# A change to a kernel

A Trainium2 kernel in Tile for eight cores. Each change is traced through the code before it is run; then its result is given, and at the end why.

## The inputs

From the reference program:

~~~python
kernel_name = 'mk_vit_tower_d1_tok_img768_r4_4aaa94'
~~~

The reference program's inputs, by name, type and shape, before any split over the cores:

~~~text
x: bfloat16 [64, 3, 224, 224]
L0_tok_W: bfloat16 [768, 192]
L0_tok_b: bfloat16 [192]
L0_tok_pos_table: bfloat16 [197, 192]
L0_tok_class_token: bfloat16 [1, 1, 192]
L0_attn_qkv_w: bfloat16 [576, 192]
L0_attn_qkv_b: bfloat16 [576]
L0_attn_proj_w: bfloat16 [192, 192]
L0_attn_proj_b: bfloat16 [192]
L0_ffn_w_router: bfloat16 [8, 192]
L0_ffn_expert_bias: bfloat16 [8]
L0_ffn_Wg: bfloat16 [8, 384, 192]
L0_ffn_Wu: bfloat16 [8, 384, 192]
L0_ffn_Wd: bfloat16 [8, 192, 384]
L0_ffn_sg: bfloat16 [384, 192]
L0_ffn_su: bfloat16 [384, 192]
L0_ffn_sd: bfloat16 [192, 384]
~~~

## The kernel

This version passes the check below.

~~~python
import concourse.bass as bass
import concourse.tile as tile
from concourse import mybir
from concourse.masks import make_identity
from concourse.kernels.custom_comms.mesh import tile_mesh_allgather_device
BF = mybir.dt.bfloat16
FH = mybir.dt.float16
F32 = mybir.dt.float32
I32 = mybir.dt.int32
ACTF = mybir.ActivationFunctionType
OP = mybir.AluOpType
AX = mybir.AxisListType
NB = 8
NP = 4
T = 128
S0 = 70
N = 198
NT = 197
N2 = 2 * N
D = 192
NH = 12
NE = 8
F = 384
THR = 4.52e-5
GROUPS = [[0, 1], [2, 3]]
LAG = 2
BIG = 1e30
HOPS = 2
FILL = 0
ENGS = {mybir.EngineType.PE, mybir.EngineType.Activation}
U32 = mybir.dt.uint32
def input_shard_spec():
    return {"x": (("core_a", "core_b", "hbm"), None, None, None)}
def kernel(tc, ins, outs):
    nc = tc.nc
    out = outs[0]
    cols = [0.0]
    def mm(o, lhsT, rhs, start, stop):
        cols[0] += lhsT.shape[0] / 128 * o.free_size()
        nc.tensor.matmul(o, lhsT, rhs, start=start, stop=stop)
    def tr(o, i, idn):
        cols[0] += i.shape[0] / 128 * idn.shape[-1]
        nc.tensor.transpose(o, i, idn)
    x = ins["x"]
    W = ins["L0_tok_W"]
    qkv_w = ins["L0_attn_qkv_w"]
    qkv_b = ins["L0_attn_qkv_b"]
    proj_w = ins["L0_attn_proj_w"]
    proj_b = ins["L0_attn_proj_b"]
    with (
        tc.tile_pool(name="const", bufs=1) as cp,
        tc.tile_pool(name="big", bufs=1) as big,
        tc.tile_pool(name="work", bufs=2) as wk,
        tc.tile_pool(name="work3", bufs=3) as wk3,
        tc.tile_pool(name="work4", bufs=5) as wk4,
        tc.tile_pool(name="dram", bufs=1, space=bass.MemoryType.DRAM) as dp,
        tc.tile_pool(name="pw", bufs=7, space=bass.MemoryType.PSUM) as pw,
        tc.tile_pool(name="po", bufs=1, space=bass.MemoryType.PSUM) as po,
    ):
        dwt = cp.tile([128, 512], BF, name="dwt")
        nc.vector.memset(dwt[:], 0.0)
        wemb = cp.tile([112, 16, D], BF, name="wemb")
        xts = []
        for p in range(NP):
            xt = big.tile([112, 32 + 3136], BF, name="xt", tag=f"xt{p % 2}")
            nc.vector.memset(xt[:, 0:16], 0.0)
            nc.vector.memset(xt[:, 16 + 3136 :], 0.0)
            xts.append(xt)
        def load_x(p, eng):
            for s in range(2):
                for c in range(3):
                    q0 = 64 * s + 16 * c
                    eng.dma_start(
                        xts[p][q0 : q0 + 16, 16 : 16 + 3136].rearrange("p (h w) -> p h w", w=224),
                        x[2 * p + s, c].rearrange("(h p) w -> p h w", p=16),
                    )
        for s in range(2):
            nc.scalar.dma_start(
                wemb[64 * s : 64 * s + 48, :, :],
                W.rearrange("(p w) d -> p w d", w=16),
            )
        load_x(0, nc.sync)
        pos = cp.tile([T, 2, D], BF, name="pos")
        bb = cp.tile([T, 2, D], BF, name="bb")
        nc.vector.memset(pos[:, 1, :], 0.0)
        wq = cp.tile([96, 6, D], BF, name="wq")
        nc.gpsimd.dma_start(wq[:], qkv_w.rearrange("(a p) c -> p a c", p=96))
        for t in range(2):
            nr = T - t
            nc.scalar.dma_start(pos[0:nr, t, :], ins["L0_tok_pos_table"][S0 * t : S0 * t + nr, :])
            nc.scalar.dma_start(bb[:, t, :], ins["L0_tok_b"][:].partition_broadcast(T))
        nc.scalar.dma_start(bb[0:1, 0, :], ins["L0_tok_class_token"][0])
        wqk0 = cp.tile([128, 768], BF, name="wqk0")
        wqk1 = cp.tile([128, 768], BF, name="wqk1")
        wv0 = cp.tile([128, D], BF, name="wv0")
        wv1 = cp.tile([128, D], BF, name="wv1")
        wp0 = cp.tile([128, D], BF, name="wp0")
        wp1 = cp.tile([128, D], BF, name="wp1")
        wr0 = cp.tile([128, NE], BF, name="wr0")
        wr1 = cp.tile([128, NE], BF, name="wr1")
        for z in (wqk0, wqk1):
            nc.vector.memset(z[:], 0.0)
        for z in (wv1, wp1, wr1):
            nc.vector.memset(z[0:64, :], 0.0)
        for qk in range(2):
            nc.scalar.dma_start(
                wqk1[0:1, qk * 384 : (qk + 1) * 384].rearrange("o (h e) -> o h e", e=32)[:, :, 0:16],
                qkv_b[qk * D : (qk + 1) * D].rearrange("(o h d) -> o h d", o=1, d=16),
            )
        nc.scalar.dma_start(wv1[0:1, :], qkv_b[2 * D : 3 * D].rearrange("(o d) -> o d", o=1))
        load_x(1, nc.sync)
        wp = cp.tile([96, 2, D], BF, name="wp")
        nc.gpsimd.dma_start(wp[:], proj_w.rearrange("(a p) c -> p a c", p=96))
        nc.gpsimd.dma_start(wp1[0:1, :], proj_b[:].rearrange("(o d) -> o d", o=1))
        wr = cp.tile([NE, D], BF, name="wr")
        nc.gpsimd.dma_start(wr[:], ins["L0_ffn_w_router"][:, :])
        ebias = cp.tile([T, NE], BF, name="ebias")
        nc.gpsimd.dma_start(ebias[:], ins["L0_ffn_expert_bias"][:].partition_broadcast(T))
        ident = cp.tile([128, 128], FH, name="ident")
        make_identity(nc, ident[:])
        identb = cp.tile([128, 128], BF, name="identb")
        make_identity(nc, identb[:])
        posb = cp.tile([T, 2, D], F32, name="posb")
        nc.vector.tensor_tensor(posb[:], pos[:], bb[:], OP.add)
        def w_transpose(ap, d0, d1, pad):
            k = ap.shape[0]
            ps = pw.tile([128, 2, 512], BF, name="ptr", tag="pw")
            tr(ps[:, 0, 0:k], ap[:, 0:128], identb[0:k, 0:k])
            tr(ps[64:128, 1, 0:k], ap[:, 128:192], identb[0:k, 0:k])
            s0, s1 = ps[:, 0, 0:k], ps[64:128, 1, 0:k]
            if pad:
                d0 = d0.rearrange("p (h e) -> p h e", e=32)[:, :, 0:16]
                d1 = d1.rearrange("p (h e) -> p h e", e=32)[:, :, 0:16]
                s0 = s0.rearrange("p (h d) -> p h d", d=16)
                s1 = s1.rearrange("p (h d) -> p h d", d=16)
            nc.scalar.copy(d0, s0)
            nc.vector.tensor_copy(d1, s1)
        for a in range(4):
            w_transpose(wq[:, a, :], wqk0[:, 192 * a : 192 * a + 192], wqk1[64:128, 192 * a : 192 * a + 192], True)
        for a in range(2):
            w_transpose(wq[:, 4 + a, :], wv0[:, 96 * a : 96 * a + 96], wv1[64:128, 96 * a : 96 * a + 96], False)
        kick = pw.tile([T, 512], F32, name="kick", tag="pw")
        for i in range(10):
            mm(kick[:], dwt[:, 0:128], dwt[:], start=True, stop=True)
        kout = cp.tile([1, 2], F32, name="kout")
        nc.vector.tensor_copy(kout[:], kick[0:1, 0:2])
        def late_weights():
            for a in range(2):
                w_transpose(wp[:, a, :], wp0[:, 96 * a : 96 * a + 96], wp1[64:128, 96 * a : 96 * a + 96], False)
            w_transpose(wr[:], wr0[:, :], wr1[64:128, :], False)
            yield
        wgT = big.tile([128, NE + 1, 2, F], BF, name="wgT")
        wuT = big.tile([128, NE + 1, 2, F], BF, name="wuT")
        wdT = big.tile([128, NE + 1, 3, D], BF, name="wdT")
        for e in [NE] + list(range(NE)):
            if e == 0:
                load_x(2, nc.sync)
            if e == 6:
                load_x(3, nc.sync)
            g_src = ins["L0_ffn_Wg"][e] if e < NE else ins["L0_ffn_sg"]
            u_src = ins["L0_ffn_Wu"][e] if e < NE else ins["L0_ffn_su"]
            d_src = ins["L0_ffn_Wd"][e] if e < NE else ins["L0_ffn_sd"]
            for c, lo in ((0, 0), (1, 64)):
                nc.sync.dma_start_transpose(wgT[:, e, c, :], g_src[:, lo : lo + 128])
                nc.sync.dma_start_transpose(wuT[:, e, c, :], u_src[:, lo : lo + 128])
            nc.sync.dma_start_transpose(wdT[:, e, :, :], d_src[:, :])
        h = big.tile([T, 2 * NB, D], F32, name="h")
        vaug = big.tile([T, NB, 2, NH, 17], FH, name="vaug")
        nc.vector.memset(vaug[:], 1.0)
        dup = 2 * T - N
        vmask = cp.tile([T, 2], F32, name="vmask")
        nc.gpsimd.memset(vmask[:], 1.0)
        nc.gpsimd.affine_select(
            out=vmask[:, 1:2], in_=vmask[:, 1:2], compare_op=OP.is_ge, fill=0.0,
            base=-dup, pattern=[[0, 1]], channel_multiplier=1,
        )
        nc.gpsimd.affine_select(
            out=vmask[:, 1:2], in_=vmask[:, 1:2], compare_op=OP.not_equal, fill=0.0,
            base=-(T - 1), pattern=[[0, 1]], channel_multiplier=1,
        )
        for b in range(NB):
            nc.gpsimd.tensor_scalar(vaug[:, b, 1, :, 16], vaug[:, b, 1, :, 16], vmask[:, 1:2], None, OP.mult)
        aug = []
        for i in range(5):
            a = big.tile([128, N2 if i == 0 else N], FH, name=f"aug{i}")
            nc.gpsimd.memset(a[0:64, :], 0.0)
            nc.gpsimd.memset(a[0:1, :], 1.0)
            aug.append(a)
        spads = []
        for i in range(2):
            a = big.tile([T, 2, NH, 32], FH, name=f"spad{i}")
            nc.gpsimd.memset(a[:], 0.0)
            spads.append(a)
        kmul = cp.tile([128, 1], F32, name="kmul")
        kadd = cp.tile([128, 1], F32, name="kadd")
        nc.gpsimd.memset(kmul[:], 1.0)
        nc.gpsimd.memset(kadd[:], 0.0)
        for j in range(4):
            for z, fv in ((kmul, 0.0), (kadd, 1.0)):
                nc.gpsimd.affine_select(
                    out=z[:], in_=z[:], compare_op=OP.not_equal, fill=fv,
                    base=-16 - 32 * j, pattern=[[0, 1]], channel_multiplier=1,
                )
        k256 = cp.tile([128, 1], F32, name="k256")
        nc.gpsimd.tensor_scalar(k256[:], kadd[:], 256.0, None, OP.mult)
        mpad = cp.tile([T, 2, NH, 32], FH, name="mpad")
        smx = cp.tile([T, 2], F32, name="smx")
        qs = cp.tile([128, 3, N], FH, name="qs")
        ks = cp.tile([128, 3, N], FH, name="ks")
        Ex = cp.tile([T, 2, N2], BF, name="Ex")
        onef = cp.tile([T, 1], F32, name="onef")
        nc.gpsimd.memset(onef[:], 1.0)
        mhalf = cp.tile([T, 4], F32, name="mhalf")
        nc.gpsimd.memset(mhalf[:], -0.5)
        tri = cp.tile([T, T], BF, name="tri")
        nc.gpsimd.memset(tri[:], 1.0)
        nc.gpsimd.affine_select(
            out=tri[:], in_=tri[:], compare_op=OP.is_ge, fill=0.0,
            base=-1, pattern=[[1, T]], channel_multiplier=-1,
        )
        ones = cp.tile([T, T], BF, name="ones")
        nc.gpsimd.memset(ones[:], 1.0)
        iota = cp.tile([T, T], BF, name="iota")
        nc.gpsimd.iota(iota[:], [[1, T]], base=0, channel_multiplier=0, allow_small_or_imprecise_dtypes=True)
        rev = cp.tile([T, NE], F32, name="rev")
        nc.gpsimd.iota(rev[:], [[-1, NE]], base=NE, channel_multiplier=0, allow_small_or_imprecise_dtypes=True)
        GR = []
        G_OF = {}
        for gi, pairs in enumerate(GROUPS):
            nt = 4 * len(pairs)
            nblk = (2 * NT * 2 * len(pairs) + NE * (T - 1)) // T
            g = dict(pairs=pairs, nt=nt, nblk=nblk)
            g["oh"] = big.tile([T, nt, 2, NE], F32, name=f"oh{gi}")
            g["msk"] = big.tile([T, nt + 1, NE], BF, name=f"msk{gi}")
            nc.gpsimd.memset(g["msk"][:, nt, :], 0.0)
            g["w"] = big.tile([T, nt, 2], F32, name=f"wt{gi}")
            val = big.tile([T, nt, 2], F32, name=f"val{gi}")
            nc.gpsimd.iota(val[:, :, 0], [[0, nt]], base=0, channel_multiplier=1, allow_small_or_imprecise_dtypes=True)
            nc.gpsimd.iota(val[:, :, 1], [[1, nt]], base=0, channel_multiplier=0, allow_small_or_imprecise_dtypes=True)
            nc.gpsimd.tensor_tensor(
                val[:].rearrange("p (s t) k -> p s t k", t=2), val[:].rearrange("p (s t) k -> p s t k", t=2),
                vmask[:].unsqueeze(1).unsqueeze(3).to_broadcast([T, nt // 2, 2, 2]), OP.mult,
            )
            g["val"] = val
            g["xd"] = dp.tile([nt * T, D], FH, name=f"xd{gi}")
            g["ys"] = dp.tile([nblk * T, D], BF, name=f"ys{gi}")
            GR.append(g)
            for i, p in enumerate(pairs):
                G_OF[p] = (g, 4 * i)
        xg1s = []
        for i in range(3):
            a = big.tile([128, 2 * T], FH, name=f"xg1_{i}")
            nc.gpsimd.memset(a[0:64, :], 0.0)
            xg1s.append(a)
        def rsqrt(dst, src, n):
            xm = wk3.tile([T, n], F32, name="xm", tag="xm")
            tmp = wk3.tile([T, n], F32, name="tmp", tag="tmp")
            nc.vector.tensor_scalar(xm[:], src, 1e-24, None, OP.max)
            nc.vector.tensor_scalar(
                tmp[:].bitcast(I32), xm[:].bitcast(I32), 1, None, OP.logical_shift_right
            )
            nc.vector.tensor_scalar(
                dst.bitcast(I32), tmp[:].bitcast(I32), -1.0, float(0x5F3759DF), OP.mult, OP.add
            )
            for _ in range(2):
                nc.vector.tensor_tensor(tmp[:], dst, dst, OP.mult)
                nc.vector.scalar_tensor_tensor(tmp[:], tmp[:], -0.5, xm[:], OP.mult, OP.mult)
                nc.vector.scalar_tensor_tensor(dst, tmp[:], 1.5, dst, OP.add, OP.mult)
        def ln_stats(b):
            st = wk3.tile([T, 2, 6], F32, name="st", tag="st")
            mv = wk3.tile([T, 2, 2], F32, name="mv", tag="mv")
            for t in range(2):
                nc.vector.bn_stats(st[:, t, :], h[:, 2 * b + t, :])
                nc.vector.bn_aggr(mv[:, t, :], st[:, t, :])
            rs = wk3.tile([T, 2], F32, name="rs", tag="rs")
            nc.gpsimd.tensor_scalar(rs[:], mv[:, :, 1], 1e-5, None, OP.add)
            nc.gpsimd.tensor_tensor(rs[:], rs[:], mhalf[:, 0:2], OP.pow)
            return b, mv, rs
        def ln_apply(args, dst):
            b, mv, rs = args
            nb = wk3.tile([T, 2], F32, name="nb", tag="nb")
            nc.vector.scalar_tensor_tensor(nb[:], mv[:, :, 0], -1.0, rs[:], OP.mult, OP.mult)
            for t in range(2):
                nc.scalar.activation(
                    dst[:, t, :], h[:, 2 * b + t, :], ACTF.Identity, scale=rs[:, t : t + 1], bias=nb[:, t : t + 1]
                )
        def transpose_pair(srcs, dst0, dst1):
            ps = pw.tile([128, 2, 2, 256], FH, name="ptr", tag="pw")
            for s in range(2):
                for t in range(2):
                    o = S0 * t
                    tr(ps[:, 0, s, o : o + T], srcs[s][:, t, 0:128], ident[0:T, 0:T])
                    tr(ps[64:128, 1, s, o : o + T], srcs[s][:, t, 128:192], ident[0:T, 0:T])
            nc.vector.tensor_copy(dst0[:].rearrange("p (s n) -> p s n", s=2), ps[:, 0, :, 0:N])
            nc.scalar.copy(dst1[64:128, :].rearrange("p (s n) -> p s n", s=2), ps[64:128, 1, :, 0:N])
        def transpose_img(src, dst0, dst1):
            ps = pw.tile([128, 2, 256], FH, name="ptr", tag="pw")
            for t in range(2):
                o = S0 * t
                tr(ps[:, 0, o : o + T], src[:, t, 0:128], ident[0:T, 0:T])
                tr(ps[64:128, 1, o : o + T], src[:, t, 128:192], ident[0:T, 0:T])
            nc.vector.tensor_copy(dst0, ps[:, 0, 0:N])
            nc.scalar.copy(dst1, ps[64:128, 1, 0:N])
        def tok_mm(ps_ap, l0, l1, o, r0, r1):
            mm(ps_ap, l0[:, o : o + T], r0, start=True, stop=False)
            mm(ps_ap, l1[:, o : o + T], r1, start=False, stop=True)
        def attn_out(o_ps, dst):
            rl = wk3.tile([T, 2, NH], F32, name="rl", tag="rl")
            nc.vector.reciprocal(rl[:], o_ps[:, :, :, 16])
            nc.vector.tensor_tensor(
                dst[:].rearrange("p t (h d) -> p t h d", d=16), o_ps[:, :, :, 0:16],
                rl[:].unsqueeze(3).to_broadcast([T, 2, NH, 16]), OP.mult,
            )
            return rl
        def av(o_ps, E, u, b):
            for hh in range(2):
                hd = 2 * u + hh
                for i in range(2):
                    for t in range(2):
                        c = t * N + S0 * i
                        mm(
                            o_ps[:, i, hd, :], E[:, hh, c : c + T], vaug[:, b, t, hd, :],
                            start=(t == 0), stop=(t == 1),
                        )
        PS = [dict() for _ in range(NP)]
        x2T = {}
        def pre(p):
            xt = xts[p]
            st = PS[p]
            pse = [pw.tile([T, 2, 256], F32, name="pemb", tag="pw") for _ in range(2)]
            for t in range(2):
                for w in range(16):
                    for s in range(2):
                        st_ = S0 * 16 * t + w
                        mm(
                            pse[s][:, t, 0:D],
                            xt[64 * s : 64 * s + 48, st_ : st_ + (T - 1) * 16 + 1 : 16],
                            wemb[64 * s : 64 * s + 48, w, :],
                            start=(w == 0), stop=(w == 15),
                        )
                    if w == 7:
                        yield
                if t == 0:
                    yield
            lns = []
            for s in range(2):
                b = 2 * p + s
                nc.vector.tensor_tensor(h[:, 2 * b : 2 * b + 2, :], pse[s][:, :, 0:D], posb[:], OP.add)
                lns.append(ln_stats(b))
            yield
            yield
            xn = []
            for s in range(2):
                xb = wk.tile([T, 2, D], FH, name="xb", tag=f"xb{s}")
                ln_apply(lns[s], xb)
                xn.append(xb)
            yield
            yield
            hT0 = wk.tile([128, N2], FH, name="hT0", tag="hT0")
            hT1 = aug[0]
            transpose_pair(xn, hT0, hT1)
            yield
            qk = wk.tile([128, 6, N2], FH, name="qk", tag="qk")
            st["qk"] = qk
            for m in (0, 3, 1, 4, 2, 5):
                ps = pw.tile([128, 512], F32, name="pqk", tag="pw")
                mm(ps[:, 0:N2], wqk0[:, 128 * m : 128 * m + 128], hT0[:], start=True, stop=False)
                mm(ps[:, 0:N2], wqk1[:, 128 * m : 128 * m + 128], hT1[:], start=False, stop=True)
                nc.scalar.copy(qk[:, m, :], ps[:, 0:N2])
                if m >= 3:
                    yield
            for s in range(2):
                b = 2 * p + s
                ps = pw.tile([T, 2, 256], F32, name="pv", tag="pw")
                for t in range(2):
                    tok_mm(ps[:, t, 0:D], hT0, hT1, s * N + S0 * t, wv0[:], wv1[:])
                for t in range(2):
                    nc.scalar.activation(
                        vaug[:, b, t, :, 0:16], ps[:, t, 0:D].rearrange("p (h d) -> p h d", d=16),
                        ACTF.Identity, scale=vmask[:, t : t + 1],
                    )
            yield
        class Unit:
            def __init__(self, kind, p, s, u):
                self.kind, self.p, self.s, self.u = kind, p, s, u
            def scores(self):
                p, s, u = self.p, self.s, self.u
                st = PS[p]
                sss = []
                E = wk4.tile([T, 2, N2], BF, name="E", tag="E")
                for hh in range(2):
                    ss = pw.tile([T, 512], F32, name="ss", tag="pw")
                    hd = 2 * u + hh
                    g, j = hd // 4, hd % 4
                    r = slice(32 * j, 32 * j + 32)
                    for t in range(2):
                        if self.kind == 1:
                            qk = st["qk"]
                            c = s * N + S0 * t
                            lhs, rhs = qk[r, 3 + g, c : c + T], qk[r, g, s * N : (s + 1) * N]
                        else:
                            sT, sK = st["sT", s]
                            lhs, rhs = sK[r, g, S0 * t : S0 * t + T], sT[r, g, :]
                        mm(ss[:, t * N : (t + 1) * N], lhs, rhs, start=True, stop=True)
                    sss.append(ss)
                for hh in range(2):
                    nc.scalar.activation(E[:, hh, :], sss[hh][:, 0:N2], ACTF.Exp, scale=0.25 if self.kind == 1 else 10.0)
                self.E = E
            def mask(self):
                if self.kind == 2:
                    M = wk.tile([T, 2, N2], BF, name="M", tag="M")
                    nc.vector.tensor_scalar(M[:], self.E[:], THR, None, OP.is_ge)
                    Em = wk3.tile([T, 2, N2], BF, name="Em", tag="Em")
                    nc.vector.tensor_tensor(Em[:], M[:], self.E[:], OP.mult)
                    self.E = Em
            def av(self):
                p, s, u = self.p, self.s, self.u
                st = PS[p]
                if u == 0:
                    st["po"] = po.tile([T, 2, NH, 17], F32, name="po", tag="po")
                av(st["po"], self.E, u, 2 * p + s)
                if u == 5:
                    o = wk.tile([T, 2, D], FH, name="o", tag=f"o{self.kind}_{s}")
                    rl = attn_out(st["po"], o)
                    if self.kind == 1:
                        if s == 0:
                            st["ok"] = wk.tile([T, 4, 2 * NH], F32, name="okt", tag="okt")
                        ok = st["ok"]
                        lsum = st["po"][:, :, :, 16]
                        nc.vector.tensor_scalar(
                            ok[:, 2 * s, :].rearrange("p (t h) -> p t h", t=2), lsum, BIG, None, OP.is_le
                        )
                        nc.vector.tensor_scalar(
                            ok[:, 2 * s + 1, :].rearrange("p (t h) -> p t h", t=2), rl[:], BIG, None, OP.is_le
                        )
                    st[("o", self.kind, s)] = o
        def check(p):
            st = PS[p]
            ok1 = wk.tile([T, 1], F32, name="ok1", tag="ok1")
            nc.vector.tensor_reduce(ok1[:], st["ok"][:].rearrange("p a b -> p (a b)"), AX.X, OP.min)
            for _ in range(HOPS):
                yield
            cnt = pw.tile([T, 512], F32, name="cnt", tag="pw")
            mm(cnt[0:1, 0:1], ok1[:], onef[:], start=True, stop=True)
            bad = wk.tile([1, 1], I32, name="bad", tag="bad")
            nc.vector.tensor_scalar(bad[:], cnt[0:1, 0:1], float(T) - 0.5, None, OP.is_le)
            yield
            yield
            rv = nc.values_load(
                bad[0:1, 0:1], engines=ENGS | {mybir.EngineType.DVE}, min_val=0, max_val=1,
                skip_runtime_bounds_check_because="a comparison gives 0 or 1",
            )
            with tc.If(rv > 0):
                for s in range(2):
                    safe_attn1(p, s)
            yield
        def safe_attn1(p, s):
            st = PS[p]
            qk = st["qk"]
            sl = slice(s * N, (s + 1) * N)
            bank = pw.tile([T, 512], F32, name="bank", tag="pw")
            o_ps = pw.tile([T, 2, NH, 17], F32, name="obank", tag="pw")
            ps = bank[:].rearrange("p (t n) -> p t n", t=2)
            nc.vector.memset(mpad[:], 0.0)
            for hd in range(NH):
                g, j = hd // 4, hd % 4
                r = slice(32 * j, 32 * j + 32)
                for t in range(2):
                    c = s * N + S0 * t
                    nc.tensor.matmul(ps[:, t, 0:NT], qk[r, g, c : c + T], qk[r, 3 + g, s * N : s * N + NT], start=True, stop=True)
                nc.vector.tensor_reduce(smx[:], ps[:, :, 0:NT], AX.X, OP.max)
                nc.vector.tensor_scalar(mpad[:, :, hd, 16], smx[:], -1.0 / 256, None, OP.mult)
            sps = bank[:].bitcast(FH)[:, 0:768].rearrange("p (g n) -> p g n", g=3)
            for g in range(3):
                for t in range(2):
                    nc.tensor.transpose(
                        sps[:, g, S0 * t : S0 * t + T],
                        mpad[:, t, 4 * g : 4 * g + 4, :].rearrange("p a e -> p (a e)"), ident[0:T, 0:T],
                    )
            nc.vector.tensor_tensor(qs[:], qk[:, 0:3, sl], sps[:, :, 0:N], OP.add)
            nc.vector.tensor_scalar(ks[:], qk[:, 3:6, sl], k256[:, 0:1], None, OP.add)
            nc.vector.memset(ks[:, :, NT:N], 0.0)
            for u in range(6):
                for hh in range(2):
                    hd = 2 * u + hh
                    g, j = hd // 4, hd % 4
                    r = slice(32 * j, 32 * j + 32)
                    for t in range(2):
                        nc.tensor.matmul(bank[:, t * N : (t + 1) * N], ks[r, g, S0 * t : S0 * t + T], qs[r, g, :], start=True, stop=True)
                    nc.scalar.activation(Ex[:, hh, :], bank[:, 0:N2], ACTF.Exp, scale=0.25)
                av(o_ps, Ex, u, 2 * p + s)
            attn_out(o_ps, st["o", 1, s])
        def mid(p, s):
            st = PS[p]
            yield
            yield
            yield
            oT0 = wk.tile([128, N], FH, name="oT0", tag="oT0")
            a = aug[1 + s]
            transpose_img(st["o", 1, s], oT0[:], a[64:128, :])
            yield
            ps = pw.tile([T, 2, 256], F32, name="pproj", tag="pw")
            for t in range(2):
                tok_mm(ps[:, t, 0:D], oT0, a, S0 * t, wp0[:], wp1[:])
            pj = wk.tile([T, 2, D], F32, name="pj", tag="pj")
            nc.scalar.copy(pj[:], ps[:, :, 0:D])
            sq = wk.tile([T, 2, D], F32, name="sq", tag="sq")
            nc.scalar.activation(sq[:], ps[:, :, 0:D], ACTF.Square)
            yield
            ssum = wk.tile([T, 2 * NH], F32, name="ssum", tag="ssum")
            nc.vector.tensor_reduce(ssum[:], sq[:].rearrange("p t (h d) -> p (t h) d", d=16), AX.X, OP.add)
            ri = wk.tile([T, 2 * NH], F32, name="ri", tag="ri")
            rsqrt(ri[:], ssum[:], 2 * NH)
            r2 = wk.tile([T, 2 * NH], F32, name="r2", tag="r2")
            nc.vector.tensor_tensor(r2[:], ri[:], ri[:], OP.mult)
            spad = spads[s]
            nc.vector.tensor_tensor(
                spad[:, :, :, 0:16], pj[:].rearrange("p t (h d) -> p t h d", d=16),
                ri[:].rearrange("p (t h) -> p t h", t=2).unsqueeze(3).to_broadcast([T, 2, NH, 16]), OP.mult,
            )
            nc.vector.scalar_tensor_tensor(
                spad[:].rearrange("p t h e -> p (t h) e")[:, :, 16], ssum[:], -1.0, r2[:], OP.mult, OP.mult
            )
            yield
            yield
            yield
            sps = pw.tile([128, 3, 256], FH, name="sps", tag="pw")
            for g in range(3):
                for t in range(2):
                    tr(
                        sps[:, g, S0 * t : S0 * t + T],
                        spad[:, t, 4 * g : 4 * g + 4, :].rearrange("p a e -> p (a e)"), ident[0:T, 0:T],
                    )
            sT = wk.tile([128, 3, N], FH, name="sT", tag=f"sT{s}")
            nc.vector.tensor_copy(sT[:], sps[:, :, 0:N])
            sK = wk.tile([128, 3, N], FH, name="sK", tag=f"sK{s}")
            nc.scalar.activation(sK[:], sps[:, :, 0:N], ACTF.Identity, scale=kmul[:, 0:1], bias=kadd[:, 0:1])
            st["sT", s] = (sT, sK)
            yield
        def post(p, s):
            st = PS[p]
            b = 2 * p + s
            g, t0 = G_OF[p]
            if p not in x2T:
                xT0 = big.tile([128, N2], FH, name=f"xT0_{p}")
                xT1 = big.tile([128, N2], FH, name=f"xT1_{p}")
                nc.gpsimd.memset(xT1[0:64, :], 0.0)
                x2T[p] = (xT0, xT1)
            xT0, xT1 = x2T[p]
            yield
            yield
            yield
            oT0 = wk.tile([128, N], FH, name="oT0", tag="oT0b")
            a = aug[3 + s]
            transpose_img(st["o", 2, s], oT0[:], a[64:128, :])
            yield
            ps = pw.tile([T, 2, 256], F32, name="pproj", tag="pw")
            for t in range(2):
                tok_mm(ps[:, t, 0:D], oT0, a, S0 * t, wp0[:], wp1[:])
            nc.vector.tensor_tensor(h[:, 2 * b : 2 * b + 2, :], h[:, 2 * b : 2 * b + 2, :], ps[:, :, 0:D], OP.add)
            ln = ln_stats(b)
            yield
            yield
            xb = wk.tile([T, 2, D], FH, name="xb", tag=f"xb{s}")
            ln_apply(ln, xb)
            yield
            yield
            transpose_img(xb, xT0[:, s * N : (s + 1) * N], xT1[64:128, s * N : (s + 1) * N])
            r0 = (t0 + 2 * s) * T
            nc.sync.dma_start(g["xd"][r0 : r0 + 2 * T, :].rearrange("(t p) d -> p t d", p=T), xb[:])
            yield
        def router(p):
            g, t0 = G_OF[p]
            xT0, xT1 = x2T[p]
            lg = pw.tile([T, 4, NE], F32, name="lg", tag="pw")
            for s in range(2):
                for t in range(2):
                    tok_mm(lg[:, 2 * s + t, :], xT0, xT1, s * N + S0 * t, wr0[:], wr1[:])
            sh = [T, 4, NE]
            def small(nm):
                return wk.tile([T, 4], F32, name=nm, tag=nm)
            def bc(a):
                return a[:].unsqueeze(2).to_broadcast(sh)
            mx = small("mx")
            nc.vector.tensor_reduce(mx[:], lg[:], AX.X, OP.max)
            ex = wk.tile(sh, F32, name="ex", tag="ex")
            nc.vector.tensor_tensor(ex[:], lg[:], bc(mx), OP.subtract)
            nc.scalar.activation(ex[:], ex[:], ACTF.Exp)
            yield
            sm = small("sm")
            nc.vector.tensor_reduce(sm[:], ex[:], AX.X, OP.add)
            rsm = small("rsm")
            nc.vector.reciprocal(rsm[:], sm[:])
            sc = wk.tile(sh, F32, name="sc", tag="sc")
            nc.vector.tensor_tensor(sc[:], ex[:], bc(rsm), OP.mult)
            sel = wk.tile(sh, F32, name="sel", tag="sel")
            nc.vector.tensor_tensor(sel[:], sc[:], ebias[:].unsqueeze(1).to_broadcast(sh), OP.add)
            oh = g["oh"][:, t0 : t0 + 4, :, :]
            mk = wk.tile(sh, F32, name="mk", tag="mk")
            m1 = small("m1")
            ts = wk.tile([T, 4, 2], F32, name="ts", tag="ts")
            for k in range(2):
                nc.vector.tensor_reduce(m1[:], sel[:], AX.X, OP.max)
                nc.vector.tensor_tensor(mk[:], sel[:], bc(m1), OP.is_equal)
                nc.vector.tensor_tensor(mk[:], mk[:], rev[:].unsqueeze(1).to_broadcast(sh), OP.mult)
                nc.vector.tensor_reduce(m1[:], mk[:], AX.X, OP.max)
                nc.vector.tensor_tensor(oh[:, :, k, :], mk[:], bc(m1), OP.is_equal)
                nc.vector.tensor_tensor(mk[:], oh[:, :, k, :], sc[:], OP.mult)
                nc.vector.tensor_reduce(ts[:, :, k], mk[:], AX.X, OP.add)
                if k == 0:
                    nc.vector.scalar_tensor_tensor(sel[:], oh[:, :, 0, :], -1e30, sel[:], OP.mult, OP.add)
            nc.vector.tensor_tensor(sm[:], ts[:, :, 0], ts[:, :, 1], OP.add)
            rs2 = small("rs2")
            nc.vector.tensor_scalar(sm[:], sm[:], 1e-9, 2.0, OP.add, OP.mult)
            nc.vector.reciprocal(rs2[:], sm[:])
            nc.vector.tensor_tensor(g["w"][:, t0 : t0 + 4, :], ts[:], rs2[:].unsqueeze(2).to_broadcast([T, 4, 2]), OP.mult)
            nc.vector.tensor_tensor(
                oh.rearrange("p (s t) k e -> p s t (k e)", t=2), oh.rearrange("p (s t) k e -> p s t (k e)", t=2),
                vmask[:].unsqueeze(1).unsqueeze(3).to_broadcast([T, 2, 2, 2 * NE]), OP.mult,
            )
            nc.vector.tensor_tensor(g["msk"][:, t0 : t0 + 4, :], oh[:, :, 0, :], oh[:, :, 1, :], OP.add)
            yield
        def dispatch(g):
            nt, nblk = g["nt"], g["nblk"]
            msk, oh = g["msk"], g["oh"]
            for _ in range(4):
                yield
            rk = pw.tile([T, 512], F32, name="rk", tag="pw")
            mm(rk[:, 0 : (nt + 1) * NE], tri[:], msk[:].rearrange("p t e -> p (t e)"), start=True, stop=False)
            for t in range(nt):
                mm(
                    rk[:, (t + 1) * NE : (nt + 1) * NE].rearrange("p (t e) -> p t e", e=NE), ones[:],
                    msk[:, t, :].unsqueeze(1).to_broadcast([T, nt - t, NE]), start=False, stop=(t == nt - 1),
                )
            ti = wk.tile([T, NE], I32, name="ti", tag="ti")
            nc.vector.tensor_scalar(ti[:], rk[:, nt * NE : (nt + 1) * NE], float(T - 1), None, OP.add)
            nc.vector.tensor_scalar(ti[:], ti[:], 7, None, OP.logical_shift_right)
            cs = wk.tile([T, 4, 16], F32, name="cs", tag="cs")
            nc.vector.memset(cs[:], 0.0)
            nc.vector.tensor_copy(cs[:, 0, 8:16], ti[:])
            for i in range(3):
                d = 1 << i
                nc.vector.tensor_tensor(cs[:, i + 1, 8:16], cs[:, i, 8:16], cs[:, i, 8 - d : 16 - d], OP.add)
            be = wk.tile([1, nblk, NE], F32, name="be", tag="be")
            nc.vector.tensor_tensor(
                be[:], cs[0:1, 3, 8:16].unsqueeze(1).to_broadcast([1, nblk, NE]),
                iota[0:1, 0:nblk].unsqueeze(2).to_broadcast([1, nblk, NE]), OP.is_le,
            )
            bf_ = wk.tile([1, nblk], F32, name="bf_", tag="bf_")
            nc.vector.tensor_reduce(bf_[:], be[:], AX.X, OP.add)
            bi = wk.tile([1, nblk], I32, name="bi", tag="bi")
            nc.vector.tensor_scalar(bi[:], bf_[:], float(NE - 1), None, OP.min)
            g["bi"] = bi
            yield
            ex = wk.tile([T, NE], F32, name="exc", tag="exc")
            nc.vector.tensor_tensor(ex[:], cs[:, 3, 8:16], cs[:, 0, 8:16], OP.subtract)
            sl = wk.tile([T, nt, NE], F32, name="sl", tag="sl")
            nc.vector.scalar_tensor_tensor(
                sl[:], ex[:].unsqueeze(1).to_broadcast([T, nt, NE]), float(T),
                rk[:, 0 : nt * NE].rearrange("p (t e) -> p t e", e=NE), OP.mult, OP.add,
            )
            so = wk.tile([T, nt, 2, NE], F32, name="so", tag="so")
            nc.vector.tensor_tensor(so[:], oh[:], sl[:].unsqueeze(2).to_broadcast([T, nt, 2, NE]), OP.mult)
            sf = wk.tile([T, nt * 2], F32, name="sf", tag="sf")
            nc.vector.tensor_reduce(sf[:], so[:].rearrange("p t k e -> p (t k) e"), AX.X, OP.add)
            si = big.tile([T, nt * 2], U32, name="si", tag=f"si{nt}_{g['pairs'][0]}")
            nc.vector.tensor_copy(si[:], sf[:])
            g["si"] = si
            li = wk.tile([T, 2, nt * 2], U32, name="li", tag="li")
            nc.vector.tensor_scalar(li[:, 0, :], si[:], 7, None, OP.logical_shift_right)
            nc.vector.tensor_scalar(li[:, 1, :], si[:], 127, None, OP.bitwise_and)
            lf = wk.tile([T, 2, nt * 2], F32, name="lf", tag="lf")
            nc.vector.tensor_copy(lf[:], li[:])
            yield
            eq = big.tile([T, nt * 2, nblk], F32, name="eq", tag="eq_1")
            nc.vector.tensor_tensor(
                eq[:], lf[:, 0, :].unsqueeze(2).to_broadcast([T, nt * 2, nblk]),
                iota[:, 0:nblk].unsqueeze(1).to_broadcast([T, nt * 2, nblk]), OP.is_equal,
            )
            B = big.tile([T, nt, 2, 2, nblk], BF, name="B", tag="B_1")
            for q in range(2):
                for k in range(2):
                    nc.vector.tensor_tensor(
                        B[:, :, k, q, :], eq[:].rearrange("p (t k) n -> p t k n", k=2)[:, :, k, :],
                        g["val"][:, :, q : q + 1].to_broadcast([T, nt, nblk]), OP.mult,
                    )
            yield
            for _ in range(2):
                yield
            ivp = pw.tile([T, 512], F32, name="ivp", tag="pw")
            for i in range(nt * 2):
                A_ = wk3.tile([T, T], BF, name="A_", tag="A_")
                nc.vector.tensor_scalar(A_[:], iota[:], lf[:, 1, i : i + 1], None, OP.is_equal)
                mm(
                    ivp[:, 0 : 2 * nblk], A_[:], B[:, i // 2, i % 2, :, :].rearrange("p q n -> p (q n)"),
                    start=(i == 0), stop=(i == nt * 2 - 1),
                )
                if i % 8 == 7:
                    yield
            iv0 = wk.tile([T, nblk], F32, name="iv0", tag="iv0")
            nc.vector.tensor_copy(iv0[:], ivp[:, 0:nblk])
            iv = wk.tile([T, nblk], U32, name="iv", tag="iv")
            nc.vector.scalar_tensor_tensor(iv[:], ivp[:, nblk : 2 * nblk], float(T), iv0[:], OP.mult, OP.add)
            g["xg"] = []
            for j in range(nblk):
                xg = big.tile([T, D], FH, name="xg", tag=f"xg{j % 10}")
                nc.gpsimd.indirect_dma_start(
                    xg[:], None, g["xd"][:, :], bass.IndirectOffsetOnAxis(ap=iv[:, j : j + 1], axis=0)
                )
                g["xg"].append(xg)
            yield
        def ffn_core(e, xs, act, n):
            gp = pw.tile([128, 512], F32, name="gp", tag="pw")
            up = pw.tile([128, 512], F32, name="up", tag="pw")
            for ps, w in ((gp, wgT), (up, wuT)):
                for f in range(3):
                    for c in range(2):
                        wsl = w[:, e, c, 128 * f : 128 * f + 128] if isinstance(e, int) else w[:, bass.ds(e, 1), c, 128 * f : 128 * f + 128]
                        mm(ps[:, n * f : n * f + n], wsl, xs[c], start=(c == 0), stop=(c == 1))
            sg = wk3.tile([128, 3 * n], BF, name="sg", tag="sg")
            nc.scalar.activation(sg[:], gp[:, 0 : 3 * n], ACTF.Tanh, scale=0.5)
            gs = wk3.tile([128, 3 * n], BF, name="gs", tag="gs")
            nc.vector.scalar_tensor_tensor(gs[:], sg[:], 1.0, gp[:, 0 : 3 * n], OP.add, OP.mult)
            nc.vector.tensor_tensor(act[:].rearrange("p f n -> p (f n)"), gs[:], up[:, 0 : 3 * n], OP.mult)
        def routed(g):
            nblk = g["nblk"]
            xcur = {}
            acts = {}
            es = {}
            def s1(j):
                if j % 2 == 0:
                    k = min(2, nblk - j)
                    ps = pw.tile([128, 2, 2, T], FH, name="xps", tag="pw")
                    for i in range(k):
                        tr(ps[:, 0, i, :], g["xg"][j + i][:, 0:128], ident[:])
                        tr(ps[64:128, 1, i, :], g["xg"][j + i][:, 128:192], ident[:])
                    x0 = wk3.tile([128, 2 * T], FH, name="xg0", tag="xg0")
                    x1 = xg1s[(j // 2) % 3]
                    nc.scalar.copy(x0[:, 0 : k * T], ps[:, 0, 0:k, :].rearrange("p i n -> p (i n)"))
                    nc.scalar.copy(x1[64:128, 0 : k * T], ps[64:128, 1, 0:k, :].rearrange("p i n -> p (i n)"))
                    for i in range(k):
                        xcur[j + i] = (x0[:, i * T : (i + 1) * T], x1[:, i * T : (i + 1) * T])
            def s2(j):
                _, v = nc.values_load_multi_w_load_instructions(
                    g["bi"][0:1, j : j + 1], engines=[mybir.EngineType.PE], min_val=0, max_val=NE - 1,
                    skip_runtime_bounds_check_because="clamped to NE - 1 when computed",
                )
                es[j] = v[0]
                acts[j] = wk4.tile([128, 3, T], BF, name="actb", tag="actb")
                ffn_core(es[j], xcur[j], acts[j], T)
            def s3(j):
                yps = pw.tile([T, 512], F32, name="yps", tag="pw")
                for f in range(3):
                    mm(yps[:, 0:D], acts[j][:, f, :], wdT[:, bass.ds(es[j], 1), f, :], start=(f == 0), stop=(f == 2))
                yb = wk3.tile([T, D], BF, name="yb", tag="yb")
                nc.scalar.copy(yb[:], yps[:, 0:D])
                nc.sync.dma_start(g["ys"][j * T : (j + 1) * T, :], yb[:])
            for i in range(nblk + 3):
                if i < nblk:
                    s1(i)
                if 0 <= i - 1 < nblk:
                    s2(i - 1)
                if 0 <= i - 3 < nblk:
                    s3(i - 3)
                yield
        def shared(p):
            xT0, xT1 = x2T[p]
            def down(q, act):
                yps = pw.tile([T, 512], F32, name="yps", tag="pw")
                for f in range(3):
                    mm(yps[:, 0:D], act[:, f, :], wdT[:, NE, f, :], start=(f == 0), stop=(f == 2))
                hq = h[:, 4 * p + q, :]
                nc.vector.scalar_tensor_tensor(hq, yps[:, 0:D], 0.5, hq, OP.mult, OP.add)
            acts = []
            for q in range(5):
                if q < 4:
                    o = (q // 2) * N + S0 * (q % 2)
                    act = wk4.tile([128, 3, T], BF, name="actb", tag="actb")
                    ffn_core(NE, (xT0[:, o : o + T], xT1[:, o : o + T]), act, T)
                    acts.append(act)
                if q > 0:
                    down(q - 1, acts[q - 1])
                yield
        def combine(g):
            nq = 4 * len(g["pairs"])
            yks = {}
            def gather(i):
                for k in range(2):
                    yg = wk.tile([T, D], BF, name="yg", tag=f"yg{i % 2}_{k}")
                    nc.gpsimd.indirect_dma_start(
                        yg[:], None, g["ys"][:, :],
                        bass.IndirectOffsetOnAxis(ap=g["si"][:, 2 * i + k : 2 * i + k + 1], axis=0),
                    )
                    yks[i, k] = yg
            for i in range(min(3, nq)):
                gather(i)
            yield
            yield
            yield
            for pi, p in enumerate(g["pairs"]):
                for q in range(4):
                    i = 4 * pi + q
                    if i + 3 < nq:
                        gather(i + 3)
                    if q % 2 == 0:
                        ob = wk.tile([T, 2, D], BF, name="ob", tag="ob")
                    hq = h[:, 4 * p + q, :]
                    nc.vector.scalar_tensor_tensor(hq, yks[i, 0][:], g["w"][:, i, 0:1], hq, OP.mult, OP.add)
                    nc.vector.scalar_tensor_tensor(ob[:, q % 2, :], yks[i, 1][:], g["w"][:, i, 1:2], hq, OP.mult, OP.add)
                    if q % 2 == 1:
                        send(2 * p + q // 2, ob)
                    yield
        def send(b, ob):
            allp = wk.tile([T, 8, 2 * D], BF, name="allp", tag="allp")
            tile_mesh_allgather_device(
                tc, allp[:], ob[:].rearrange("p a d -> p (a d)"), "R P F -> S P R F", replica_groups=[list(range(8))]
            )
            v = allp[:].rearrange("p r (t d) -> p r t d", t=2)
            ov = out[:, :, :].rearrange("(r b) n d -> n r b d", r=8)
            nc.sync.dma_start(ov[0:T, :, b, :], v[:, :, 0, :])
            nc.sync.dma_start(ov[T:NT, :, b, :], v[2 * T - N : T - 1, :, 1, :])
        done = set()
        started = set()
        active = []
        images = []
        for i in range(2 * NP + LAG):
            if i < 2 * NP:
                images.append((1, i // 2, i % 2))
            if i >= LAG:
                images.append((2, (i - LAG) // 2, (i - LAG) % 2))
        names = {}
        def task(name, gen, needs):
            names[name] = (gen, needs)
        for p in range(NP):
            task(f"pre{p}", lambda p=p: pre(p), ([f"pre{p - 1}"] if p else []) + ([f"chk{p - 2}"] if p > 1 else []))
            if p == 0:
                task("late", late_weights, ["pre0"])
        for p in range(NP):
            for s in range(2):
                if s == 0:
                    task(f"chk{p}", lambda p=p: check(p), [f"a1{p}0", f"a1{p}1"])
                task(f"mid{p}{s}", lambda p=p, s=s: mid(p, s), [f"chk{p}", "late"])
                task(f"post{p}{s}", lambda p=p, s=s: post(p, s), [f"a2{p}{s}"])
            task(f"router{p}", lambda p=p: router(p), [f"post{p}0", f"post{p}1"])
        for gi, g in enumerate(GR):
            prev = [f"routed{gi - 1}"] if gi else []
            task(f"disp{gi}", lambda g=g: dispatch(g), [f"router{p}" for p in g["pairs"]])
            for p in g["pairs"]:
                task(f"shared{p}", lambda p=p: shared(p), [f"router{p}"] + ([f"shared{p - 1}"] if p else []))
            task(f"routed{gi}", lambda g=g: routed(g), [f"disp{gi}"] + prev)
            task(f"comb{gi}", lambda g=g: combine(g), [f"routed{gi}"] + ([f"disp{gi + 1}"] if gi + 1 < len(GR) else []) + [f"shared{p}" for p in g["pairs"]] + ([f"comb{gi - 1}"] if gi else []))
        def sides(new=True):
            if new:
                for nm, (gen, needs) in names.items():
                    if nm not in started and all(d in done for d in needs):
                        started.add(nm)
                        active.append([nm, gen(), None])
            for item in list(active):
                nm, it, last = item
                if last is None and not new:
                    continue
                try:
                    item[2] = next(it)
                except StopIteration:
                    active.remove(item)
                    done.add(nm)
        pipe = [None] * 3
        units = []
        n_done = len(names) + 4 * NP
        with tc.manual_schedule(engines=ENGS):
            while len(done) < n_done:
                cur = None
                if not units:
                    for im in images:
                        if (f"pre{im[1]}" if im[0] == 1 else f"mid{im[1]}{im[2]}") in done:
                            units = [Unit(*im, u) for u in range(6)]
                            images.remove(im)
                            break
                if units:
                    cur = units.pop(0)
                    cur.scores()
                sides()
                if pipe[0]:
                    pipe[0].mask()
                sides(False)
                if pipe[-1]:
                    c = pipe[-1]
                    c.av()
                    if c.u == 5:
                        done.add(f"a{c.kind}{c.p}{c.s}")
                sides(False)
                pipe = [cur] + pipe[:-1]
~~~

## The check

Each version is built for the chip and then run in the instruction-level simulator with its race detector on. The run must end, and the outputs must be finite and agree with the reference within bounds. A version can fail by a data race, a semaphore race, a deadlock, NaN or inf, wrong values, a read of memory that it has not written, or a refusal by the build. The simulator fills memory that was never written with NaN and refuses most reads of bytes that still belong to an earlier tile. Tile gives a tile its slot at its first write; tiles of one tag take their slots in the order in which the code first writes them, while other ready work may be reordered; a deadlock over slots is found when the kernel is built.

## Change 1, to the kernel above

~~~diff
--- before.py
+++ after.py
@@ -23,7 +23,6 @@
 F = 384
 THR = 4.52e-5
 GROUPS = [[0, 1], [2, 3]]
-LAG = 2
 BIG = 1e30
 HOPS = 2
 FILL = 0
@@ -57,8 +56,6 @@
         tc.tile_pool(name="pw", bufs=7, space=bass.MemoryType.PSUM) as pw,
         tc.tile_pool(name="po", bufs=1, space=bass.MemoryType.PSUM) as po,
     ):
-        dwt = cp.tile([128, 512], BF, name="dwt")
-        nc.vector.memset(dwt[:], 0.0)
         wemb = cp.tile([112, 16, D], BF, name="wemb")
         xts = []
         for p in range(NP):
@@ -139,11 +136,6 @@
             w_transpose(wq[:, a, :], wqk0[:, 192 * a : 192 * a + 192], wqk1[64:128, 192 * a : 192 * a + 192], True)
         for a in range(2):
             w_transpose(wq[:, 4 + a, :], wv0[:, 96 * a : 96 * a + 96], wv1[64:128, 96 * a : 96 * a + 96], False)
-        kick = pw.tile([T, 512], F32, name="kick", tag="pw")
-        for i in range(10):
-            mm(kick[:], dwt[:, 0:128], dwt[:], start=True, stop=True)
-        kout = cp.tile([1, 2], F32, name="kout")
-        nc.vector.tensor_copy(kout[:], kick[0:1, 0:2])
         def late_weights():
             for a in range(2):
                 w_transpose(wp[:, a, :], wp0[:, 96 * a : 96 * a + 96], wp1[64:128, 96 * a : 96 * a + 96], False)
@@ -203,7 +195,6 @@
                 )
         k256 = cp.tile([128, 1], F32, name="k256")
         nc.gpsimd.tensor_scalar(k256[:], kadd[:], 256.0, None, OP.mult)
-        mpad = cp.tile([T, 2, NH, 32], FH, name="mpad")
         smx = cp.tile([T, 2], F32, name="smx")
         qs = cp.tile([128, 3, N], FH, name="qs")
         ks = cp.tile([128, 3, N], FH, name="ks")
@@ -360,7 +351,7 @@
             hT1 = aug[0]
             transpose_pair(xn, hT0, hT1)
             yield
-            qk = wk.tile([128, 6, N2], FH, name="qk", tag="qk")
+            qk = wk3.tile([128, 6, N2], FH, name="qk", tag="qk")
             st["qk"] = qk
             for m in (0, 3, 1, 4, 2, 5):
                 ps = pw.tile([128, 512], F32, name="pqk", tag="pw")
@@ -420,11 +411,11 @@
                     st["po"] = po.tile([T, 2, NH, 17], F32, name="po", tag="po")
                 av(st["po"], self.E, u, 2 * p + s)
                 if u == 5:
-                    o = wk.tile([T, 2, D], FH, name="o", tag=f"o{self.kind}_{s}")
+                    o = (wk3 if self.kind == 1 else wk).tile([T, 2, D], FH, name="o", tag=f"o{self.kind}_{s}")
                     rl = attn_out(st["po"], o)
                     if self.kind == 1:
                         if s == 0:
-                            st["ok"] = wk.tile([T, 4, 2 * NH], F32, name="okt", tag="okt")
+                            st["ok"] = wk3.tile([T, 4, 2 * NH], F32, name="okt", tag="okt")
                         ok = st["ok"]
                         lsum = st["po"][:, :, :, 16]
                         nc.vector.tensor_scalar(
@@ -434,14 +425,15 @@
                             ok[:, 2 * s + 1, :].rearrange("p (t h) -> p t h", t=2), rl[:], BIG, None, OP.is_le
                         )
                     st[("o", self.kind, s)] = o
-        def check(p):
-            st = PS[p]
-            ok1 = wk.tile([T, 1], F32, name="ok1", tag="ok1")
-            nc.vector.tensor_reduce(ok1[:], st["ok"][:].rearrange("p a b -> p (a b)"), AX.X, OP.min)
+        def check(pairs):
+            ok1 = wk.tile([T, 2], F32, name="ok1", tag="ok1")
+            for i, p in enumerate(pairs):
+                nc.vector.tensor_reduce(ok1[:, i : i + 1], PS[p]["ok"][:].rearrange("p a b -> p (a b)"), AX.X, OP.min)
+            nc.vector.tensor_tensor(ok1[:, 0:1], ok1[:, 0:1], ok1[:, 1:2], OP.min)
             for _ in range(HOPS):
                 yield
             cnt = pw.tile([T, 512], F32, name="cnt", tag="pw")
-            mm(cnt[0:1, 0:1], ok1[:], onef[:], start=True, stop=True)
+            mm(cnt[0:1, 0:1], ok1[:, 0:1], onef[:], start=True, stop=True)
             bad = wk.tile([1, 1], I32, name="bad", tag="bad")
             nc.vector.tensor_scalar(bad[:], cnt[0:1, 0:1], float(T) - 0.5, None, OP.is_le)
             yield
@@ -451,13 +443,15 @@
                 skip_runtime_bounds_check_because="a comparison gives 0 or 1",
             )
             with tc.If(rv > 0):
-                for s in range(2):
-                    safe_attn1(p, s)
+                for p in pairs:
+                    for s in range(2):
+                        safe_attn1(p, s)
             yield
         def safe_attn1(p, s):
             st = PS[p]
             qk = st["qk"]
             sl = slice(s * N, (s + 1) * N)
+            mpad = spads[s]
             bank = pw.tile([T, 512], F32, name="bank", tag="pw")
             o_ps = pw.tile([T, 2, NH, 17], F32, name="obank", tag="pw")
             ps = bank[:].rearrange("p (t n) -> p t n", t=2)
@@ -823,23 +817,23 @@
         started = set()
         active = []
         images = []
-        for i in range(2 * NP + LAG):
-            if i < 2 * NP:
-                images.append((1, i // 2, i % 2))
-            if i >= LAG:
-                images.append((2, (i - LAG) // 2, (i - LAG) % 2))
+        for kind, i in (
+            (1, 0), (1, 1), (1, 2), (1, 3), (1, 4), (2, 0), (1, 5), (2, 1), (1, 6), (2, 2), (1, 7), (2, 3),
+            (2, 4), (2, 5), (2, 6), (2, 7),
+        ):
+            images.append((kind, i // 2, i % 2))
         names = {}
         def task(name, gen, needs):
             names[name] = (gen, needs)
         for p in range(NP):
-            task(f"pre{p}", lambda p=p: pre(p), ([f"pre{p - 1}"] if p else []) + ([f"chk{p - 2}"] if p > 1 else []))
+            task(f"pre{p}", lambda p=p: pre(p), ([f"pre{p - 1}"] if p else []) + (["chk0"] if p > 2 else []))
             if p == 0:
                 task("late", late_weights, ["pre0"])
         for p in range(NP):
             for s in range(2):
-                if s == 0:
-                    task(f"chk{p}", lambda p=p: check(p), [f"a1{p}0", f"a1{p}1"])
-                task(f"mid{p}{s}", lambda p=p, s=s: mid(p, s), [f"chk{p}", "late"])
+                if s == 0 and p % 2 == 0:
+                    task(f"chk{p // 2}", lambda p=p: check([p, p + 1]), [f"a1{q}{i}" for q in (p, p + 1) for i in range(2)])
+                task(f"mid{p}{s}", lambda p=p, s=s: mid(p, s), [f"chk{p // 2}", "late"])
                 task(f"post{p}{s}", lambda p=p, s=s: post(p, s), [f"a2{p}{s}"])
             task(f"router{p}", lambda p=p: router(p), [f"post{p}0", f"post{p}1"])
         for gi, g in enumerate(GR):
~~~

### Trace

1. The hunks in order.
 - `LAG`, `dwt`, `kick`, `kout` are removed (const SBUF, one `pw` tile, ten matmuls).
 - `mpad` is removed. In `safe_attn1` the name becomes `spads[s]`, `[T, 2, NH, 32]` FH.
 - `qk`, kind-1 `o` and `okt` move from `wk` (2 slots) to `wk3` (3 slots).
 - `check(pairs)` reduces two `ok` tiles into `ok1` `[T, 2]`. Its If covers four `safe_attn1` calls.
 - `images` becomes an explicit list.
 - `pre3` needs `chk0`, and `pre2` no longer needs a check. `chk0` covers p = 0, 1 and `chk1` covers p = 2, 3. `mid{p}{s}` needs `chk{p // 2}`.

2. The removed warm-up. `dwt` was read only by the `kick` matmuls and `kick` only by `kout`. Nothing reads `kout`. `LAG` was used only in the old image loop. No remaining line names any of them.

3. `mpad = spads[s]`. Are its bytes defined, and are the pads still zero afterwards? `nc.vector.memset(mpad[:], 0.0)` clears the whole tile, then only column 16 is written for all 12 heads. A later `mid` rewrites columns 0:16 and 16, so 17..31 stay zero. Shape and dtype equal the old tile. Closed for a single user at a time.

4. `check`. `ok1[:, 0:1]` and `ok1[:, 1:2]` are both written by reductions before the `tensor_tensor` min. `PS[p]["ok"]` exists because `chk0` needs a100, a101, a110 and a111. The matmul takes `ok1[:, 0:1]`, a `[128, 1]` stationary operand as before. It is legal, and the count is 128 when both pairs are good.

5. The If body now makes 4 × 2 = 8 tiles of tag `pw` against 7 slots. Within one call, every reader of `bank` and `o_ps` is traced before the next call's first write, so reuse is possible in trace order. How slot releases behave inside an If cannot be settled from the printed lines, so no finding is rested on it.

6. Slot lifetimes in `wk3`. `qk` of p = 3 is the fourth tile and needs the release of p = 0's. Its last accessors are the scores of (1,0) and (1,1) and the If of `chk0`. `pre3` waits for `chk0` by name, so those are earlier in program order. `okt` of p = 3 follows the same `chk0`. The fourth `o1_0` needs `mid00`'s transposes, which start right after `chk0`, well before image (1,6) ends. `qk` adds 4752 bytes a partition, and 2560 bytes leave with `mpad` and `dwt`, so growth is small.

7. Which tasks start together? After the last step of `chk0`, `sides()` finds ready all of `mid00`, `mid01`, `mid10`, `mid11`, since each needs `[f"chk{p // 2}", "late"]` and p // 2 is 0 for p = 0 and 1. They start in one loop, in the order `names` holds them: `mid00`, `mid01`, `mid10`, `mid11`. Before the change, only the two with the same p became ready together, with s = 0 and s = 1.

8. Do they advance in lockstep? `item[2] = next(it)` stores the yielded value, and every `yield` yields None. In `sides(False)`, `if last is None and not new: continue` therefore skips every item. Only the full `sides()` advances tasks, one step each per trip, in `active` order. Four mids run step for step.

9. Trip 4 by hand, after the three opening yields. `a = aug[1 + s]` depends on s alone.
 - `mid00`: `transpose_img(st["o", 1, s], oT0[:], a[64:128, :])` writes `aug[1]` from image (p0, s0).
 - `mid01`: writes `aug[2]` from (p0, s1).
 - `mid10`: writes `aug[1]` again from (p1, s0).
 - `mid11`: writes `aug[2]` again from (p1, s1).

 Trip 5: `mid00` runs `tok_mm(ps[:, t, 0:D], oT0, a, S0 * t, wp0[:], wp1[:])`. It takes its own `oT0` but finds in `aug[1][64:128]` dims 128..191 of image (p1, s0). Dependency tracking preserves this traced order and does not repair it, because `aug[1]` is one tile, not a rotated one.

10. Does the same happen to `spads`? Trip 6: `mid00` writes `spad[:, :, :, 0:16]` and column 16 of `spads[0]`, then yields three times. In the same trip 6, `mid10` writes the same bytes. Trip 9: `mid00` transposes `spad[:, t, 4 * g : 4 * g + 4, :]` into `sps`, and reads the values of `mid10`. So `sT`/`sK` of (p0, s0) hold the projected tokens of (p1, s0), and likewise for s = 1. `st["sT", s]` then feeds the kind-2 scores of images (2,0) and (2,1), while `av` uses `vaug` of the right image. The similarity matrix belongs to another image.

11. The second wave. `chk1` releases `mid20`, `mid21`, `mid30`, `mid31` together, and the same collisions give p = 2 the similarities of p = 3. Half of all images are affected on each core.

12. Could slots stop the build first? Tag `oT0` has 2 slots and four tiles are first written on trip 4. The third, a vector copy, waits for `mid00`'s projection matmuls of trip 5. PE and Activation keep written order, but that matmul needs only `oT0` tile 1 and `aug[1]`, whose last write is an Activation copy fed by earlier PE transposes. Two `ptr` tiles stay held meanwhile, leaving five `pw` slots for `pproj00`. No cycle closes.

13. Tag `pj` also has 2 slots. `mid10`'s `nc.scalar.copy(pj[:], ...)` waits on Activation for `mid00`'s vector write of `spad` on trip 6. That chain reads `sq` tile 1 and `pj` tile 1, both finished, and uses vector and fresh `ssum`, `ri`, `r2` slots. It asks nothing of later Activation work, and the vector engine is outside `ENGS`, so ready work may be brought forward. `sq` is freed by the first reduction. `sT{s}` has two slots for `mid00` and `mid10`. No cycle closes here either.

14. Race or NaN? The overwrites are tracked accesses to ordinary tiles, ordered by dependencies, and all bytes are written finite values. Column 16 and the projections have the usual range, so no inf follows.

15. Is the error large enough to see? The affected output passes `THR` masking, projection, the residual `h`, the second norm and top-2 routing, so a changed token can also change experts. Where attention 2 is dominated by the diagonal or is nearly uniform, the error would shrink; the bound is not printed, which leaves a small chance of passing.

16. Weighing. The step 9 and 10 overwrites follow from the traced order on every schedule and touch half of the images. Slot cycles were not found, though tight `oT0`, `pj` and `pw` slots and the eight-tile If leave some possibility of a build-time deadlock. The forecast is a completed run with finite outputs that disagree with the reference.

Verdict before the run: it gives wrong values (chance of passing: 8 in 100).

### Result

The version deadlocked.

~~~text
concourse.bass_interp.DeadlockException: Deadlock detected!
Tile oT0_2159 (needed by I-2165, InstTensorCopy from kernel.py::293) is waiting for a slot of tag 'oT0' (without tag= or offset=, a tile's tag is its name) of pool 'work' (bufs=2); all of that tag's slots are held by oT0_2143, oT0_2151.
If the tiles on a line above must be live at the same time, raise bufs= for their tag or give some of them another tag.
Core 0, ins I-2166, InstTensorCopy from kernel.py::294 deadlocked waiting for instruction I-2165, InstTensorCopy from kernel.py::293 to complete in instruction I-2166
Core 0, ins I-2173, InstTensorCopy from kernel.py::293 deadlocked waiting for instruction I-2165, InstTensorCopy from kernel.py::293 to start in instruction I-2173
Core 0, ins I-2174, InstTensorCopy from kernel.py::294 deadlocked waiting for instruction I-2173, InstTensorCopy from kernel.py::293 to complete in instruction I-2174
Core 0, ins I-2174, InstTensorCopy from kernel.py::294 deadlocked waiting for instruction I-2166, InstTensorCopy from kernel.py::294 to start in instruction I-2174
Core 0, ins I-2185, InstMatmult from kernel.py::39 deadlocked waiting for instruction I-2166, InstTensorCopy from kernel.py::294 to complete in instruction I-2185
Core 0, ins I-2186, InstMatmult from kernel.py::39 deadlocked waiting for instruction I-2185, InstMatmult from kernel.py::39 to start in instruction I-2186
Core 0, ins I-2187, InstMatmult from kernel.py::39 deadlocked waiting for instruction I-2166, InstTensorCopy from kernel.py::294 to complete in instruction I-2187
Core 0, ins I-2187, InstMatmult from kernel.py::39 deadlocked waiting for instruction I-2186, InstMatmult from kernel.py::39 to start in instruction I-2187
Core 0, ins I-2189, InstTensorCopy from kernel.py::500 deadlocked waiting for instruction I-21
~~~

## Trying a fix

Line 293 is the `dst0` copy in `transpose_img`, line 294 the `dst1` copy. I-2165 needs a third `oT0` slot, and the two held ones likely belong to `mid00` and `mid01`. I-2166 waits for I-2165: both read one PSUM tile on different engines. The projection matmul I-2185 (line 39 is `mm`) waits for I-2166, likely `mid10`'s rewrite of `aug[1]`. The first slot is freed only after that matmul, so the cycle closes; step 12 missed the I-2166 link. The message is cut after I-2189. The trigger is `[f"chk{p // 2}", "late"]`, which starts four mids together. A repair must keep two mids apart on `aug[1 + s]`, `spads[s]`, `oT0` and `pj`. More `oT0` slots would leave steps 9 and 10's overwrites; ordering each odd p behind p - 1 mends all, for both checks.

~~~diff
--- before.py
+++ after.py
@@ -834,5 +834,5 @@
                 if s == 0 and p % 2 == 0:
                     task(f"chk{p // 2}", lambda p=p: check([p, p + 1]), [f"a1{q}{i}" for q in (p, p + 1) for i in range(2)])
-                task(f"mid{p}{s}", lambda p=p, s=s: mid(p, s), [f"chk{p // 2}", "late"])
+                task(f"mid{p}{s}", lambda p=p, s=s: mid(p, s), [f"chk{p // 2}", "late"] + ([f"mid{p - 1}{s}"] if p % 2 else []))
                 task(f"post{p}{s}", lambda p=p, s=s: post(p, s), [f"a2{p}{s}"])
             task(f"router{p}", lambda p=p: router(p), [f"post{p}0", f"post{p}1"])
~~~

Two mids again run at a time, with different s, so each `aug` and `spads` tile is read before its next writer and two `oT0` slots suffice. Counting trips from 0, `mid10` runs in 57 to 66, before image (2,2) starts at 75 and the If of `chk1` at 94, so the image order stays. No tile is added. Remaining risks are the eight `pw` tiles in each If and the larger `wk3`, which leaves SBUF nearly full. Passing is likely. Chance of passing: 86 in 100.

The patched version passed the check.

The pass confirms that the ordering removes the ring; it shows neither which tiles held the slots nor that `wk3` left SBUF "nearly full". The patched version was not run on a chip. The patch cures the fault and the overwrites, giving up the overlap of p and p - 1. "must keep two mids apart on" is too wide for `oT0` and `pj`: `mid00` and `mid01` still share those tags' two slots. No need names `mid10` before `mid20`; only trip counts part them.

## Why change 1 failed

The deciding rule is the reader's wait on the latest traced writer, joined to the one-bank order: the Trainium skill's PSUM page says that VectorE and ScalarE may not read one bank and quadrant at once, and `ps` takes 1024 bytes a partition in one bank. A slot whose release needs the second of the two copies cannot serve the first. Before the change each check released two mids with different s, so no third `oT0` tile was asked for while two were live.

On a chip. The build stops while the instructions are being ordered, so no program exists and nothing reaches a chip.

The trace in hindsight. Step 12 went wrong. It called `aug[1]`'s last write "an Activation copy fed by earlier PE transposes" and concluded "No cycle closes." That the copy needed only the transposes was assumed: `transpose_img` also makes it the second reader of one bank, behind the very copy that step 12 left waiting for a slot. Step 9 had already established that `mid00`'s matmul follows `mid10`'s write to `aug[1]`; joining the two closes the ring.

Step 13 took `pj` tile 1 as finished, but the copy into `pj` follows matmuls that are themselves stuck; the step shows only that `pj` adds no cycle of its own. Step 16 therefore forecast a completed run that never existed. Step 6 weighed only `qk`'s growth and left out the third slots of `o1_0`, `o1_1` and `okt`.

The overwrites of `aug` and `spads` among mids, steps 9 and 10, are real in traced order but never ran. The patched version does not have them, since the mids of one s in a checked pair now follow each other.

To carry over. When a scheduling change lets more instances of a task run together, count them against each tag's `bufs` and each fixed buffer they share, and follow a stalled copy through the other engine's read of the same PSUM bank to see whether the slot's release waits on it.
